# Vector engine stage order and lags in the layer-0 edge pipeline (`edges_0`)

A Trainium2 kernel in raw Bass, reviewed for correctness before it was run.

## The reference

~~~python
import numpy as np
import jax
import jax.numpy as jnp
def _softmax(x, axis=-1):
    return jax.nn.softmax(x, axis=axis)
def _gelu(x):
    return jax.nn.gelu(x, approximate=True)
def _silu(x):
    return jax.nn.silu(x)
def _sigmoid(x):
    return jax.nn.sigmoid(x)
def _layernorm(x, axis=-1, eps=1e-05):
    m = jnp.mean(x, axis=axis, keepdims=True)
    v = jnp.var(x, axis=axis, keepdims=True)
    return (x - m) / jnp.sqrt(v + eps)
def _scatter_add(tgt, idx, src, axis=0):
    return tgt.at[idx].add(src)
def _segment_sum(src, seg, n):
    return jax.ops.segment_sum(src, seg, n)
kernel_name = 'mk_gnn_preln_d2_gnn_r8_c17546'
def setup_inputs(seed: int=0):
    np.random.seed(seed)
    _w = jnp.asarray
    def _rec_inputs():
        import jax
        import jax.numpy as jnp
        _gk = jax.random.key(seed)
        x = -8.776e-05 + 1 * jax.random.normal(jax.random.fold_in(_gk, 1), (6250, 256), jnp.float32)
        src = jax.random.randint(jax.random.fold_in(_gk, 2), (100000,), 0, 6250, jnp.int32)
        dst = jax.random.randint(jax.random.fold_in(_gk, 3), (100000,), 0, 6250, jnp.int32)
        _o = jnp.argsort(dst, stable=True)
        src = src[_o]
        dst = dst[_o]
        edge_attr_64 = 0.000151818 + 1.00006 * jax.random.normal(jax.random.fold_in(_gk, 12), (100000, 64), jnp.float32)
        edge_type_6 = jax.random.randint(jax.random.fold_in(_gk, 14), (100000,), 0, 6, jnp.int32)
        edge_weight = jax.random.uniform(jax.random.fold_in(_gk, 15), (100000,), jnp.float32, 0.0, 4.99999)
        node_type_3 = jax.random.randint(jax.random.fold_in(_gk, 16), (6250,), 0, 3, jnp.int32)
        return (x, src, dst, edge_attr_64, edge_type_6, edge_weight, node_type_3)
    x, src, dst, edge_attr_64, edge_type_6, edge_weight, node_type_3 = _rec_inputs()
    def _L0_gnn_setup():
        import jax, jax.numpy as jnp
        import numpy as np
        H = 256
        R = 64
        N = 2500
        E = 40000
        CUTOFF_LO = 0.0
        CUTOFF_UP = 5.0
        LN_EPS = 1e-05
        def _layernorm(x, g, b):
            mu = jnp.mean(x, axis=-1, keepdims=True)
            var = jnp.var(x, axis=-1, keepdims=True)
            return (x - mu) * jax.lax.rsqrt(var + LN_EPS) * g + b
        def _cosine_cutoff(r):
            c = 0.5 * (jnp.cos(r * (jnp.pi / CUTOFF_UP)) + 1.0)
            return c * (r < CUTOFF_UP).astype(r.dtype)
        key = jax.random.key(seed)
        ks = jax.random.split(key, 16)
        def xavier(k, shape):
            fan_in, fan_out = (shape[1], shape[0])
            lim = np.sqrt(6.0 / (fan_in + fan_out))
            return jax.random.uniform(k, shape, jnp.float32, -lim, lim)
        x = jax.random.normal(ks[0], (N, H), jnp.float32)
        edge_index = jax.random.randint(ks[1], (2, E), 0, N, jnp.int64)
        edge_weight = jax.random.uniform(ks[2], (E,), jnp.float32, 0.0, CUTOFF_UP)
        edge_attr = jax.random.normal(ks[3], (E, R), jnp.float32)
        return {'x': x, 'edge_index': edge_index, 'edge_weight': edge_weight, 'edge_attr': edge_attr, 'ln_g': jnp.ones((H,), jnp.float32), 'ln_b': jnp.zeros((H,), jnp.float32), 'Wq': xavier(ks[4], (H, H)), 'bq': jnp.zeros((H,), jnp.float32), 'Wk': xavier(ks[5], (H, H)), 'bk': jnp.zeros((H,), jnp.float32), 'Wv': xavier(ks[6], (H, H)), 'bv': jnp.zeros((H,), jnp.float32), 'Wo': xavier(ks[7], (H, H)), 'bo': jnp.zeros((H,), jnp.float32), 'Wdk': xavier(ks[8], (H, R)), 'bdk': jnp.zeros((H,), jnp.float32), 'Wdv': xavier(ks[9], (H, R)), 'bdv': jnp.zeros((H,), jnp.float32)}
    _L0_gnn_all = _L0_gnn_setup()
    _L0_gnn_in = {k: v for k, v in _L0_gnn_all.items() if k in ('ln_g', 'ln_b', 'Wq', 'bq', 'Wk', 'bk', 'Wv', 'bv', 'Wo', 'bo', 'Wdk', 'bdk', 'Wdv', 'bdv')}
    del _L0_gnn_all
    def _L1_gnn_setup():
        import jax, jax.numpy as jnp
        import numpy as np
        N, E, D, T, R, H = (6250, 50000, 256, 3, 6, 4)
        DK = D // H
        OUT = H * DK
        LN_EPS = 1e-05
        key = jax.random.key(seed)
        ks = jax.random.split(key, 16)
        std = 0.02
        f32 = jnp.float32
        inp = {'x': jax.random.normal(ks[0], (N, D), f32), 'Wk': jax.random.normal(ks[1], (T, D, OUT), f32) * std, 'bk': jnp.zeros((T, OUT), f32), 'Wq': jax.random.normal(ks[2], (T, D, OUT), f32) * std, 'bq': jnp.zeros((T, OUT), f32), 'Wv': jax.random.normal(ks[3], (T, D, OUT), f32) * std, 'bv': jnp.zeros((T, OUT), f32), 'Wa': jax.random.normal(ks[4], (T, OUT, OUT), f32) * std, 'ba': jnp.zeros((T, OUT), f32), 'rel_pri': jnp.ones((R, H), f32), 'rel_att': jax.random.normal(ks[5], (R, H, DK, DK), f32) * (1.0 / np.sqrt(DK)), 'rel_msg': jax.random.normal(ks[6], (R, H, DK, DK), f32) * (1.0 / np.sqrt(DK)), 'skip': jnp.ones((T,), f32), 'ln_g': jnp.ones((T, OUT), f32), 'ln_b': jnp.zeros((T, OUT), f32), 'node_type': jax.random.randint(ks[7], (N,), 0, T), 'edge_src': jax.random.randint(ks[8], (E,), 0, N), 'edge_dst': jax.random.randint(ks[9], (E,), 0, N), 'edge_type': jax.random.randint(ks[10], (E,), 0, R), 'n_heads': H}
        return inp
    _L1_gnn_all = _L1_gnn_setup()
    _L1_gnn_in = {k: v for k, v in _L1_gnn_all.items() if k in ('Wk', 'bk', 'Wq', 'bq', 'Wv', 'bv', 'Wa', 'ba', 'rel_pri', 'rel_att', 'rel_msg', 'skip', 'ln_g', 'ln_b')}
    del _L1_gnn_all
    return {'x': x, 'src': src, 'dst': dst, 'edge_attr_64': edge_attr_64, 'edge_type_6': edge_type_6, 'edge_weight': edge_weight, 'node_type_3': node_type_3, 'L0_gnn_ln_g': _L0_gnn_in['ln_g'], 'L0_gnn_ln_b': _L0_gnn_in['ln_b'], 'L0_gnn_Wq': _L0_gnn_in['Wq'], 'L0_gnn_bq': _L0_gnn_in['bq'], 'L0_gnn_Wk': _L0_gnn_in['Wk'], 'L0_gnn_bk': _L0_gnn_in['bk'], 'L0_gnn_Wv': _L0_gnn_in['Wv'], 'L0_gnn_bv': _L0_gnn_in['bv'], 'L0_gnn_Wo': _L0_gnn_in['Wo'], 'L0_gnn_bo': _L0_gnn_in['bo'], 'L0_gnn_Wdk': _L0_gnn_in['Wdk'], 'L0_gnn_bdk': _L0_gnn_in['bdk'], 'L0_gnn_Wdv': _L0_gnn_in['Wdv'], 'L0_gnn_bdv': _L0_gnn_in['bdv'], 'L1_gnn_Wk': _L1_gnn_in['Wk'], 'L1_gnn_bk': _L1_gnn_in['bk'], 'L1_gnn_Wq': _L1_gnn_in['Wq'], 'L1_gnn_bq': _L1_gnn_in['bq'], 'L1_gnn_Wv': _L1_gnn_in['Wv'], 'L1_gnn_bv': _L1_gnn_in['bv'], 'L1_gnn_Wa': _L1_gnn_in['Wa'], 'L1_gnn_ba': _L1_gnn_in['ba'], 'L1_gnn_rel_pri': _L1_gnn_in['rel_pri'], 'L1_gnn_rel_att': _L1_gnn_in['rel_att'], 'L1_gnn_rel_msg': _L1_gnn_in['rel_msg'], 'L1_gnn_skip': _L1_gnn_in['skip'], 'L1_gnn_ln_g': _L1_gnn_in['ln_g'], 'L1_gnn_ln_b': _L1_gnn_in['ln_b']}
def reference(x, src, dst, edge_attr_64, edge_type_6, edge_weight, node_type_3, L0_gnn_ln_g, L0_gnn_ln_b, L0_gnn_Wq, L0_gnn_bq, L0_gnn_Wk, L0_gnn_bk, L0_gnn_Wv, L0_gnn_bv, L0_gnn_Wo, L0_gnn_bo, L0_gnn_Wdk, L0_gnn_bdk, L0_gnn_Wdv, L0_gnn_bdv, L1_gnn_Wk, L1_gnn_bk, L1_gnn_Wq, L1_gnn_bq, L1_gnn_Wv, L1_gnn_bv, L1_gnn_Wa, L1_gnn_ba, L1_gnn_rel_pri, L1_gnn_rel_att, L1_gnn_rel_msg, L1_gnn_skip, L1_gnn_ln_g, L1_gnn_ln_b):
    import jax
    import jax.numpy as jnp
    def _L0_gnn_ref(x, edge_index, edge_weight, edge_attr, ln_g, ln_b, Wq, bq, Wk, bk, Wv, bv, Wo, bo, Wdk, bdk, Wdv, bdv):
        import jax, jax.numpy as jnp
        import numpy as np
        H = 256
        R = 64
        N = 2500
        E = 40000
        CUTOFF_LO = 0.0
        CUTOFF_UP = 5.0
        LN_EPS = 1e-05
        def _layernorm(x, g, b):
            mu = jnp.mean(x, axis=-1, keepdims=True)
            var = jnp.var(x, axis=-1, keepdims=True)
            return (x - mu) * jax.lax.rsqrt(var + LN_EPS) * g + b
        def _cosine_cutoff(r):
            c = 0.5 * (jnp.cos(r * (jnp.pi / CUTOFF_UP)) + 1.0)
            return c * (r < CUTOFF_UP).astype(r.dtype)
        src = edge_index[0]
        dst = edge_index[1]
        x_norm = _layernorm(x, ln_g, ln_b)
        q = x_norm @ Wq.T + bq
        k = x_norm @ Wk.T + bk
        v = x_norm @ Wv.T + bv
        dk = jax.nn.silu(edge_attr @ Wdk.T + bdk)
        dv = jax.nn.silu(edge_attr @ Wdv.T + bdv)
        q_i = q[dst]
        k_j = k[src]
        v_j = v[src]
        attn = jnp.sum(q_i * k_j * dk, axis=1)
        attn = jax.nn.silu(attn) * _cosine_cutoff(edge_weight)
        msg = v_j * dv * attn[:, None]
        agg = jax.ops.segment_sum(msg, dst, num_segments=x.shape[0])
        out = agg @ Wo.T + bo
        return x + out
    def _L1_gnn_ref(x, Wk, bk, Wq, bq, Wv, bv, Wa, ba, rel_pri, rel_att, rel_msg, skip, ln_g, ln_b, node_type, edge_src, edge_dst, edge_type, n_heads):
        import jax, jax.numpy as jnp
        import numpy as np
        N, E, D, T, R, H = (6250, 50000, 256, 3, 6, 4)
        DK = D // H
        OUT = H * DK
        LN_EPS = 1e-05
        n, d = x.shape
        r, h = rel_pri.shape
        dk = rel_att.shape[-1]
        out_dim = h * dk
        ar = jnp.arange(n)
        def typed_linear(inp_, W, b):
            y = jnp.einsum('ni,tio->tno', inp_, W) + b[:, None, :]
            return y[node_type, ar]
        k = typed_linear(x, Wk, bk).reshape(n, h, dk)
        q = typed_linear(x, Wq, bq).reshape(n, h, dk)
        v = typed_linear(x, Wv, bv).reshape(n, h, dk)
        k_rel = jnp.einsum('nhd,rhde->rnhe', k, rel_att)
        v_rel = jnp.einsum('nhd,rhde->rnhe', v, rel_msg)
        key_e = k_rel[edge_type, edge_src]
        val_e = v_rel[edge_type, edge_src]
        att = (q[edge_dst] * key_e).sum(-1) * rel_pri[edge_type] / jnp.sqrt(jnp.float32(dk))
        seg = edge_dst * r + edge_type
        S = n * r
        amax = jax.ops.segment_max(att, seg, num_segments=S)
        amax = jax.lax.stop_gradient(jnp.where(jnp.isfinite(amax), amax, 0.0))
        ex = jnp.exp(att - amax[seg])
        denom = jax.ops.segment_sum(ex, seg, num_segments=S)
        w = ex / denom[seg]
        hsum = jax.ops.segment_sum(w[:, :, None] * val_e, seg, num_segments=S)
        cnt = jax.ops.segment_sum(jnp.ones((seg.shape[0],), x.dtype), seg, num_segments=S)
        t_rel = hsum.reshape(n, r, out_dim)
        present = cnt.reshape(n, r) > 0
        nrel = jnp.maximum(present.sum(-1), 1).astype(x.dtype)
        t = (t_rel * present[..., None].astype(x.dtype)).sum(1) / nrel[:, None]
        trans = typed_linear(t, Wa, ba)
        alpha = jax.nn.sigmoid(skip)[node_type][:, None]
        out = trans * alpha + x * (1.0 - alpha)
        mu = out.mean(-1, keepdims=True)
        var = out.var(-1, keepdims=True)
        normed = (out - mu) * jax.lax.rsqrt(var + LN_EPS) * ln_g[node_type] + ln_b[node_type]
        has_msg = present.any(-1)[:, None]
        return jnp.where(has_msg, normed, x)
    edge_index = jnp.stack([src, dst])
    h = jnp.maximum(_layernorm(x, axis=-1), 0.0)
    x = x + _L0_gnn_ref(h, edge_index, edge_weight, edge_attr_64, L0_gnn_ln_g, L0_gnn_ln_b, L0_gnn_Wq, L0_gnn_bq, L0_gnn_Wk, L0_gnn_bk, L0_gnn_Wv, L0_gnn_bv, L0_gnn_Wo, L0_gnn_bo, L0_gnn_Wdk, L0_gnn_bdk, L0_gnn_Wdv, L0_gnn_bdv)
    h = jnp.maximum(_layernorm(x, axis=-1), 0.0)
    x = x + _L1_gnn_ref(h, L1_gnn_Wk, L1_gnn_bk, L1_gnn_Wq, L1_gnn_bq, L1_gnn_Wv, L1_gnn_bv, L1_gnn_Wa, L1_gnn_ba, L1_gnn_rel_pri, L1_gnn_rel_att, L1_gnn_rel_msg, L1_gnn_skip, L1_gnn_ln_g, L1_gnn_ln_b, node_type_3, src, dst, edge_type_6, 4)
    return x
_drawn_inputs = setup_inputs
def setup_inputs(seed=0):
    import zlib
    import numpy as np
    out = dict(_drawn_inputs(seed))
    spreads = {'L0_gnn_ln_g': (1.0, 0.2),
     'L0_gnn_ln_b': (0.0, 0.1),
     'L0_gnn_bq': (0.0, 0.1),
     'L0_gnn_bk': (0.0, 0.1),
     'L0_gnn_bv': (0.0, 0.1),
     'L0_gnn_bo': (0.0, 0.33),
     'L0_gnn_bdk': (0.0, 0.1),
     'L0_gnn_bdv': (0.0, 0.1),
     'L1_gnn_bk': (0.0, 0.8),
     'L1_gnn_bq': (0.0, 0.8),
     'L1_gnn_bv': (0.0, 0.787),
     'L1_gnn_ba': (0.0, 0.1),
     'L1_gnn_rel_pri': (1.0, 0.6),
     'L1_gnn_skip': (1.0, 0.6),
     'L1_gnn_ln_g': (1.0, 0.2),
     'L1_gnn_ln_b': (0.0, 0.412)}
    factors = {'L1_gnn_Wk': 8.0, 'L1_gnn_Wq': 8.0, 'L1_gnn_rel_att': 8.0}
    for name, (base, spread) in spreads.items():
        noise = np.random.default_rng([zlib.crc32(name.encode()), seed]).standard_normal(out[name].shape)
        drawn = base * np.exp(spread * noise) if base else spread * noise
        out[name] = jnp.asarray(drawn.astype(out[name].dtype))
    for name, factor in factors.items():
        out[name] = (out[name] * factor).astype(out[name].dtype)
    return out
~~~

## The kernel before

This version passed the check below.

Parts that the change does not touch are left out, as marked.

~~~python
from contextlib import ExitStack
import numpy as np
import concourse.bass as bass
from concourse import mybir
F32 = mybir.dt.float32
F32R = mybir.dt.float32r
BF16 = mybir.dt.bfloat16
I32 = mybir.dt.int32
ALU = mybir.AluOpType
ACT = mybir.ActivationFunctionType
AX = mybir.AxisListType.X
ds = bass.ds
P = 128
N, E, D, R = 6250, 100000, 256, 64
TYPES, RELS, HEADS = 3, 6, 4
DK = D // HEADS
HALF = D // P
EPS = 1e-5
CUTOFF = 5.0
SUB = 21
SEG = SUB * RELS
PER_GROUP = 6
GROUP = SUB * PER_GROUP
GROUPS = -(-N // GROUP)
SUBS = GROUPS * PER_GROUP
NP = GROUPS * GROUP
MINI = 4
MINIS = E // MINI
PER_PART = 800
EP = P * PER_PART
REAL_PARTS = E // PER_PART
T0, T1 = 4, 3
CH0, CH1 = T0 * P, T1 * P
U = 8
BIG = 2.0 ** 100
FLOOR = -1e25
MIN_STEPS = 3
PARTS = 3
Q_ROW = 2 * D + 1
SUB_ROWS, SUB_COLS = 100, 3
BATCHES = NP // P + TYPES
NOBODY = 1 << 13
# ... lines 43 to 85 left out
def chunk_steps(eng, spare):
    return eng.value_load(spare[0:1, 0:1], min_val=0, max_val=1 << 20) + MIN_STEPS
def run_chunks(eng, steps, stages):
    most = max(lag for lag, _ in stages)
    for s in range(2 * U):
        for lag, f in stages:
            if s >= lag:
                f(Item(s // U, s % U - lag, U))
    with eng.Fori(2, steps) as i:
        for u in range(U):
            for lag, f in stages:
                f(Item(i, u - lag, U))
    for e in range(most):
        for lag, f in stages:
            if e < lag:
                f(Item(steps, e - lag, U))
def halves(ap):
    return ap.rearrange("(c p) n -> p c n", p=P)
def build(nc, x, rec, edge_feat_t, node_type, w0, out):
    with ExitStack() as top:
        def sem(name):
            return nc.alloc_semaphore(name=name)
        def sems(name, n):
            return [sem(f"{name}{k}") for k in range(n)]
        def keep(name, shape, dt=F32):
            return top.enter_context(nc.sbuf_tensor(name, shape, dt))
        def dram(name, shape, dt=F32):
            return nc.dram_tensor(name, shape, dt, kind="Internal").ap()
# ... lines 114 to 145 left out
def prepare(nc, c):
    sem = c["sem"]
    w0 = c["w0"]
    ROW = PER_PART // MINI
    with ExitStack() as ctx:
        def sb(name, shape, dt=F32):
            return ctx.enter_context(nc.sbuf_tensor(name, shape, dt))
# ... lines 153 to 196 left out
        counts_p = ctx.enter_context(nc.psum_tensor("counts_p", [GROUP, 2, TYPES], F32))
        who_p = ctx.enter_context(nc.psum_tensor("who_p", [BATCHES, P], F32))
        ends_p = ctx.enter_context(nc.psum_tensor("ends_p", [P, 2, REAL_PARTS], F32))
        row_p = [ctx.enter_context(nc.psum_tensor(f"row_p{a}", [1, SUBS], F32)) for a in range(2)]
# ... lines 201 to 211 left out
        LANE_STEP = 10
# ... lines 213 to 413 left out
def nodes_0(nc, c):
    sem, sems = c["sem"], c["sems"]
    w0 = c["w0"]
    UN = 4
    with ExitStack() as ctx:
        def sb(name, shape, dt=F32):
            return ctx.enter_context(nc.sbuf_tensor(name, shape, dt))
        def ps(name, shape):
            return ctx.enter_context(nc.psum_tensor(name, shape, F32))
# ... lines 423 to 628 left out
def edges_0(nc, c):
    sem, sems = c["sem"], c["sems"]
    w0 = c["w0"]
    with ExitStack() as ctx:
        def sb(name, shape, dt=F32):
            return ctx.enter_context(nc.sbuf_tensor(name, shape, dt))
        def ps(name, shape, dt=F32):
            return ctx.enter_context(nc.psum_tensor(name, shape, dt))
        PAIR = T0 // 2
        AHEAD = 4
        TILE_ORDER = tuple(h * PAIR + t for t in range(PAIR) for h in range(2))
        BIAS_REST = 32
# ... lines 641 to 677 left out
        LOADS = 3
        def first_of(s):
            return q_blk[s][:, 2 * D:Q_ROW]
        with nc.Block() as block:
            @block.sync
            def _(sp):
                sp.wait_ge(filled, 1)
                for h in range(2):
                    sp.dma_start(w_raw[h * R:(h + 1) * R, :], w0["w_edge"]).then_inc(w_loaded, 16)
                    for row in (h * R, h * R + BIAS_REST):
                        sp.dma_start(b_raw[row:row + 1, :], w0["b_edge"]).then_inc(w_loaded, 16)
                steps = chunk_steps(sp, c["steps0"])
                blk, k_in, first, n, at, quad, row, done = (
                    sp.alloc_register(name) for name in ("blk", "k_in", "first", "n", "at", "quad", "row", "done"))
# ... lines 692 to 694 left out
                def load(it):
                    k = it.slot(U)
                    b = sp.snap(blk, min_val=0, max_val=GROUPS)
                    sp.reg_load((first, n), c["runs0"][0:1, ds(b, 1), :])
                    sp.reg_mul(at, k_in, CH0 // MINI)
                    sp.reg_add(at, at, first)
                    sp.reg_mul(at, at, MINI)
                    edge = sp.snap(at, min_val=0, max_val=EP - CH0)
                    sp.reg_alu(quad, at, 2, ALU.logical_shift_right)
                    col = sp.snap(quad, min_val=0, max_val=(EP - CH0) // T0)
                    sp.reg_alu(row, blk, GROUPS - 1, ALU.min)
                    node = sp.snap(row, min_val=0, max_val=GROUPS - 1)
                    wait(sp, total_ready, it, U - 1)
                    sp.sem_inc(held, 1)
                    sp.dma_start(rec[k][:], c["rec_d"][ds(edge, CH0), :].rearrange("(p t) f -> p t f", t=T0)
                                 ).then_inc(loaded[k], 16)
                    sp.dma_start(feat[k][:], c["edge_feat_t"][:, :, ds(col, P)]).then_inc(loaded[k], 16)
                    sp.dma_start(q_blk[k][:], c["q0_d"][ds(node * P, P), :]).then_inc(loaded[k], 16)
                    if isinstance(it.i, int) and it.index == U:
                        w1 = c["w1"]
                        for dst, src in ((w1["w_o"][:], halves(w0["w_o"])),
                                         (w1["w_kvq1"][:], w0["w_kvq1"].rearrange("(a p) n -> p a n", p=P)),
                                         (w1["a_rel"][:], w0["a_rel"]), (w1["prior"][:], w0["prior"])):
                            sp.dma_start(dst, src).then_inc(c["w1_loaded"], 16)
                    sp.reg_mov(used[k], blk)
                    sp.reg_add(k_in, k_in, 1)
                    sp.reg_alu(done, k_in, n, ALU.is_ge)
                    sp.reg_add(blk, blk, done)
                    sp.reg_alu(blk, blk, GROUPS, ALU.min)
                    sp.reg_alu(done, 1, done, ALU.subtract)
                    sp.reg_mul(k_in, k_in, done)
                def store(it):
                    k = it.slot(U)
                    b = sp.snap(used[k], min_val=0, max_val=GROUPS)
                    wait(sp, total_ready, it)
                    sp.sem_inc(held, 1)
                    wait(sp, stored, it, 1, per=16)
                    sp.sem_inc(held, 1)
                    sp.dma_start(c["agg_xh_d"][ds(b * GROUP, GROUP), 0:D], total[k][:]).then_inc(stored, 16)
                run_chunks(sp, steps, ((0, load), (6, store)))
                sp.wait_ge(stored, Item(steps, -1, U).count(per=16))
                sp.sem_inc(held, 1)
                sp.wait_ge(c["w1_loaded"], 16 * len(c["w1"]))
            @block.gpsimd
            def _(pool):
                steps = chunk_steps(pool, c["steps0"])
                def gather(it):
                    k = it.slot(U)
                    wait_slot(pool, loaded, it, LOADS)
                    pool.sem_inc(held, 1)
                    wait(pool, qk_ready, it, AHEAD)
                    pool.sem_inc(held, 1)
                    wait(pool, msg_ready, it, AHEAD)
                    pool.sem_inc(held, 1)
                    for t in range(T0):
                        pool.indirect_dma_start(
                            kv[it.slot(AHEAD)][:, t, :], None, c["kv0_d"],
                            bass.IndirectOffsetOnAxis(ap=rec[k][:, t, 0:1].bitcast(I32), axis=0)
                        ).then_inc(gathered[k], 16)
                run_chunks(pool, steps, ((0, gather),))
            @block.scalar
            def _(act):
                steps = chunk_steps(act, c["steps0"])
                def split_lead(it):
                    k, s = it.slot(2), it.slot(U)
                    wait_slot(act, loaded, it, LOADS)
                    wait(act, gates_summed, it, 2, per=T0)
                    act.copy(lead[k][:], feat[s][:]).then_inc(lead_ready, 1)
                def hot_out(it):
                    k = it.slot(2)
                    wait(act, hotT_turned, it)
                    wait(act, qe_ready, it, 2)
                    act.copy(hotT[k][:], hotT_p[:]).then_inc(hotT_ready, 1)
                def attn_silu(it):
                    k = it.slot(2)
                    wait(act, attn_ready, it)
                    wait(act, weight_ready, it, 2)
                    act.activation(attn_act[k][:], attn[k][:], ACT.Silu).then_inc(attn_act_ready, 1)
                def gates_silu(half):
                    def f(it):
                        k = it.slot(2)
                        if half == 0:
                            wait(act, msg_ready, it, 2)
                            wait(act, attn_ready, it, 2)
                        for at in (2 * half, 2 * half + 1):
                            t = TILE_ORDER[at]
                            act.wait_ge(gates_summed, it.count(1, T0, at + 1))
                            act.activation(gates[k][:, t, :], gates_p[t][:], ACT.Silu).then_inc(gates_ready, 1)
                    return f
                def weigh_hot(it):
                    k = it.slot(2)
                    wait(act, weight_ready, it)
                    wait(act, msg_summed, it, 2)
                    for t in range(T0):
                        ins = act.activation(hot_w[k][:, t, :], hot[it.slot(4)][:, t, :], ACT.Copy,
                                             scale=weight[k][:, t:t + 1])
                    ins.then_inc(hot_w_ready, 1)
                run_chunks(act, steps, ((1, hot_out), (0, split_lead), (2, attn_silu), (1, gates_silu(1)),
                                        (2, weigh_hot), (0, gates_silu(0))))
            @block.vector
            def _(dve):
                dve.memset(b_raw[:], 0.0).then_inc(filled, 1)
                dve.memset(ones[:], 1.0).then_inc(filled, 1)
                for k in range(U):
                    dve.memset(total[k][:], 0.0).then_inc(filled, 1)
                dve.wait_ge(filled, U + 2)
                dve.tensor_copy(ones_r[:], ones[:])
                dve.tensor_copy(ident16[:], c["ident"][:])
                dve.wait_ge(w_loaded, 96)
                dve.tensor_copy(w_lead[:], w_raw[:])
                dve.tensor_copy(b_rows[:], b_raw[:]).then_inc(w_lead_ready, 1)
                dve.tensor_copy(b_lead[:], b_raw[:]).then_inc(w_lead_ready, 1)
                dve.wait_ge(w_lead_ready, 2)
                dve.tensor_tensor(w_rest[:], w_raw[:], w_lead[:], ALU.subtract).then_inc(w_ready, 1)
                for h in range(2):
                    row = slice(h * R + BIAS_REST, h * R + BIAS_REST + 1)
                    dve.tensor_tensor(b_rows[row, :], b_raw[row, :], b_lead[row, :], ALU.subtract).then_inc(w_ready, 1)
                steps = chunk_steps(dve, c["steps0"])
                def one_hot(it):
                    s = it.slot(U)
                    wait_slot(dve, loaded, it, LOADS)
                    wait(dve, hot_w_ready, it, 4)
                    dve.scalar_tensor_tensor(hot[it.slot(4)][:],
                                             c["iota"][:].rearrange("p (o n) -> p o n", o=1).to_broadcast([P, T0, GROUP]),
                                             first_of(s), rec[s][:, :, 1:2].to_broadcast([P, T0, GROUP]),
                                             ALU.add, ALU.is_equal).then_inc(hot_ready, 1)
                def same_block(it):
                    s = it.slot(U)
                    last = s if isinstance(it.i, int) and it.index == 0 else it.prev().slot(U)
                    wait(dve, total_ready, it, U)
                    dve.tensor_tensor(keep[s][:], first_of(s)[0:GROUP], first_of(last)[0:GROUP],
                                      ALU.is_equal).then_inc(keep_ready, 1)
                def q_times_k(it):
                    k, s = it.slot(2), it.slot(U)
                    wait(dve, qe_ready, it)
                    wait_slot(dve, gathered, it, T0)
                    dve.tensor_tensor(qk[k][:], qe_p[:], kv[it.slot(AHEAD)][:, :, 0:D], ALU.mult).then_inc(qk_ready, 1)
                def split_rest(it):
                    k, s = it.slot(2), it.slot(U)
                    wait(dve, lead_ready, it)
                    wait(dve, gates_summed, it, 2, per=T0)
                    dve.tensor_tensor(rest[k][:], feat[s][:], lead[k][:], ALU.subtract).then_inc(rest_ready, 1)
                def scores(it):
                    k = it.slot(2)
                    wait(dve, gates_ready, it, per=T0)
                    dve.sem_inc(held, 1)
                    wait(dve, qk_ready, it)
                    dve.sem_inc(held, 1)
                    for t in range(T0):
                        ins = dve.tensor_tensor_reduce(qk[k][:, t, :], qk[k][:, t, :], gates[k][:, t, 0:D], 1.0, 0.0,
                                                       ALU.mult, ALU.add, attn[k][:, t:t + 1])
                    ins.then_inc(attn_ready, 1)
                def add_total(it):
                    k, s = it.slot(2), it.slot(U)
                    wait(dve, keep_ready, it)
                    wait(dve, msg_summed, it)
                    wait(dve, stored, it, U, per=16)
                    wait(dve, total_ready, it, 1)
                    dve.scalar_tensor_tensor(total[s][:], total[it.prev().slot(U)][:], keep[s][:],
                                             sum_p[:, k, :], ALU.mult, ALU.add).then_inc(total_ready, 1)
                def weights(it):
                    k, s = it.slot(2), it.slot(U)
                    wait(dve, attn_act_ready, it)
                    wait(dve, hot_w_ready, it, 2)
                    dve.tensor_tensor(weight[k][:], attn_act[k][:], rec[s][:, :, 3], ALU.mult).then_inc(weight_ready, 1)
                def messages(it):
                    k, s = it.slot(2), it.slot(U)
                    wait(dve, msg_summed, it, 2)
                    dve.sem_inc(held, 1)
                    wait_slot(dve, gathered, it, T0)
                    dve.sem_inc(held, 1)
                    wait(dve, gates_ready, it, per=T0)
                    dve.sem_inc(held, 1)
                    dve.tensor_tensor(msg[k][:], kv[it.slot(AHEAD)][:, :, D:2 * D], gates[k][:, :, D:2 * D],
                                      ALU.mult).then_inc(msg_ready, 1)
                run_chunks(dve, steps, ((2, q_times_k), (2, messages), (2, scores), (0, one_hot), (0, same_block),
                                        (0, split_rest), (2, weights), (3, add_total)))
            @block.tensor
            def _(pe):
                pe.wait_ge(w_ready, 3)
                steps = chunk_steps(pe, c["steps0"])
                def turn(it):
                    wait(pe, hot_ready, it)
                    wait(pe, hotT_ready, it, 1)
                    for t in range(T0):
                        ins = pe.transpose(hotT_p[:, t, :], hot[it.slot(4)][:, t, :], ident16[:])
                    ins.then_inc(hotT_turned, 1)
                def edge_gates(it):
                    k = it.slot(2)
                    wait(pe, rest_ready, it)
                    for pair in range(PAIR):
                        for at in (2 * pair, 2 * pair + 1):
                            if not (isinstance(it.i, int) and it.index == 0):
                                pe.wait_ge(gates_ready, it.count(2, T0, at + 1))
                        tiles = [(TILE_ORDER[2 * pair + h], slice(h * R, (h + 1) * R)) for h in range(2)]
                        for t, rows in tiles:
                            pe.matmul(gates_p[t][:], ones_r[rows, :], b_rows[rows, :], start=True, stop=False)
                        for t, rows in tiles:
                            pe.matmul(gates_p[t][:], lead[k][rows, pair, :], w_lead[rows, :], start=False, stop=False)
                        for t, rows in tiles:
                            pe.matmul(gates_p[t][:], lead[k][rows, pair, :], w_rest[rows, :], start=False, stop=False)
                        for t, rows in tiles:
                            pe.matmul(gates_p[t][:], rest[k][rows, pair, :], w_lead[rows, :],
                                      start=False, stop=True).then_inc(gates_summed, 1)
                def q_of_edges(it):
                    k, s = it.slot(2), it.slot(U)
                    wait(pe, hotT_ready, it)
                    wait(pe, qk_ready, it, 1)
                    for t in range(T0):
                        for j in range(2):
                            ins = pe.matmul(qe_p[:, t, :], hotT[k][:, t, :],
                                            q_blk[s][0:GROUP, j * D:(j + 1) * D].bitcast(F32R),
                                            start=j == 0, stop=j == 1)
                    ins.then_inc(qe_ready, 1)
                def sum_messages(it):
                    k = it.slot(2)
                    wait(pe, hot_w_ready, it)
                    wait(pe, msg_ready, it)
                    wait(pe, total_ready, it, 1)
                    for t in range(T0):
                        ins = pe.matmul(sum_p[:, k, :], hot_w[k][:, t, :], msg[k][:, t, :],
                                        start=t == 0, stop=t == T0 - 1)
                    ins.then_inc(msg_summed, 1)
                run_chunks(pe, steps, ((1, edge_gates), (3, sum_messages), (1, q_of_edges), (0, turn)))
def nodes_1(nc, c):
    sem, sems = c["sem"], c["sems"]
    w0 = c["w0"]
    UN = 4
    KINDS = TYPES * HALF
    with ExitStack() as ctx:
        def sb(name, shape, dt=F32):
            return ctx.enter_context(nc.sbuf_tensor(name, shape, dt))
        def ps(name, shape):
            return ctx.enter_context(nc.psum_tensor(name, shape, F32))
        w_o, w_raw, a_raw, prior = (c["w1"][name] for name in ("w_o", "w_kvq1", "a_rel", "prior"))
        w_lead, w_rest = sb("w1_lead", [P, KINDS, 3 * D], F32R), sb("w1_rest", [P, KINDS, 3 * D], F32R)
        a_lead, a_rest = sb("a_lead", [P, HALF, RELS, P], F32R), sb("a_rest", [P, HALF, RELS, P], F32R)
        bias = sb("b_kvq", [P, TYPES, 3 * D])
        who_in = [sb(f"who_in{k}", [P, 2], I32) for k in range(UN)]
        who_out = [sb(f"who_out{k}", [P, 2], I32) for k in range(UN)]
        agg_xh = [sb(f"agg_xh{k}", [P, 2 * D]) for k in range(UN)]
        aggT = [sb(f"aggT{k}", [P, HALF, P]) for k in range(2)]
        x1h1 = [sb(f"x1h1_{k}", [P, 2 * D]) for k in range(UN)]
        x1, h1 = [t[:, 0:D] for t in x1h1], [t[:, D:2 * D] for t in x1h1]
        stat = [sb(f"stat_h1_{k}", [P, 6]) for k in range(UN)]
        mv = [sb(f"mv_h1_{k}", [P, 2]) for k in range(UN)]
        std = [sb(f"std_h1_{k}", [P, 1]) for k in range(UN)]
        rstd = [sb(f"rstd_h1_{k}", [P, 1]) for k in range(UN)]
        shift = [sb(f"shift_h1_{k}", [P, 1]) for k in range(UN)]
        hT_lead = [sb(f"hT_lead{k}", [P, HALF, P], F32R) for k in range(2)]
        hT_rest = [sb(f"hT_rest{k}", [P, HALF, P], F32R) for k in range(2)]
        kv = [sb(f"kv1{k}", [P, 2 * D]) for k in range(UN)]
        q = [sb(f"q1{k}", [P, D]) for k in range(2)]
        qT_lead = [sb(f"qT_lead{k}", [P, HALF, P], F32R) for k in range(2)]
        qT_rest = [sb(f"qT_rest{k}", [P, HALF, P], F32R) for k in range(2)]
        qrel = [sb(f"qrel{k}", [P, RELS * D]) for k in range(2)]
        agg_p = ps("agg_out_p", [P, 2, D])
        hT_p = ps("hT_p", [P, HALF, P])
        kv_p = ps("kv1_p", [P, 2 * D])
        q_p = ps("q1_p", [P, 2, D])
        PAIRS = RELS // 2
        rel_p = [ps(f"rel_p{k}", [P, 2, D]) for k in range(PAIRS)]
        aggT_p = agg_p[:, 0, :].rearrange("p (a n) -> p a n", a=HALF)
        qT_p = q_p[:, 1, :].rearrange("p (a n) -> p a n", a=HALF)
        scaled, w_lead_ready, w_ready = sem("a_rel_scaled"), sem("w1_leads"), sem("w1_split")
        bias_loaded = sem("b_kvq_loaded")
        who_in_loaded, who_out_loaded = sems("who_in_loaded", UN), sems("who_out_loaded", UN)
        gathered = sems("agg_xh_gathered", UN)
        aggT_turned, aggT_ready, out_summed = sem("aggT_turned"), sem("aggT_ready"), sem("out_summed")
        x1_ready, stat_ready, mean_ready, std_ready = sem("x1_ready"), sem("stat1"), sem("mean1"), sem("std1")
        rstd_ready, shift_ready, h1_ready = sem("rstd1"), sem("shift1"), sem("h1_ready")
        hT_turned, hT_lead_ready, hT_split = sem("hT_turned"), sem("hT_lead"), sem("hT_split")
        kv_summed, kv_ready, q_summed, q_ready = sem("kv1_summed"), sem("kv1_ready"), sem("q1_summed"), sem("q1_ready")
        qT_turned, qT_lead_ready, qT_split = sem("qT_turned"), sem("qT_lead"), sem("qT_split")
        rel_summed, rel_act, rel_dve = sem("rel_summed"), sem("rel_act"), sem("rel_dve")
        x_stored, kv_stored, rel_stored = sems("x1_stored", UN), sems("kv1_stored", UN), sems("qrel_stored", 2)
        held = sem("node1_held")
        qrel_rows = c["qrel_d"].rearrange("(n r) d -> n (r d)", r=RELS)
        def rounds(eng, sem_list, it, depth, per=16):
            if not (isinstance(it.i, int) and it.index < depth):
                if depth == UN:
                    eng.wait_ge(sem_list[it.slot(UN)], it.round(0) * per)
                else:
                    wait_pair(eng, sem_list, it)
        with nc.Block() as block:
            @block.sync
            def _(sp):
                sp.dma_start(bias[:].rearrange("p t n -> p (t n)"),
                             w0["b_kvq1"].rearrange("t (o n) -> o (t n)", o=1).to_broadcast([P, TYPES * 3 * D])
                             ).then_inc(bias_loaded, 16)
                def load_in(it):
                    k = it.slot(UN)
                    rows = ds(it.index * P, P)
                    rounds(sp, gathered, it, UN)
                    sp.sem_inc(held, 1)
                    sp.dma_start(who_in[k][:], c["who_d"][rows, :]).then_inc(who_in_loaded[k], 16)
                def load_out(it):
                    k = it.slot(UN)
                    rows = ds(it.index * P, P)
                    rounds(sp, kv_stored, it, UN)
                    sp.sem_inc(held, 1)
                    if not (isinstance(it.i, int) and it.index < UN):
                        wait_pair(sp, rel_stored, it.prev(2))
                        sp.sem_inc(held, 1)
                    sp.dma_start(who_out[k][:], c["who_d"][rows, :]).then_inc(who_out_loaded[k], 16)
                def store_x(it):
                    k = it.slot(UN)
                    rows = ds(it.index * P, P)
                    wait(sp, h1_ready, it)
                    sp.sem_inc(held, 1)
                    sp.dma_start(c["x1h1_d"][rows, :], x1h1[k][:]).then_inc(x_stored[k], 16)
                run_stages(sp, BATCHES, ((0, load_in), (5, store_x), (4, load_out)), UN)
                for k in range(UN):
                    sp.wait_ge(x_stored[k], 16 * len(range(k, BATCHES, UN)))
                    sp.wait_ge(kv_stored[k], 16 * len(range(k, BATCHES, UN)))
                for k in range(2):
                    sp.wait_ge(rel_stored[k], 16 * len(range(k, BATCHES, 2)))
            @block.gpsimd
            def _(pool):
                def gather(it):
                    k = it.slot(UN)
                    wait_slot(pool, who_in_loaded, it)
                    pool.sem_inc(held, 1)
                    wait(pool, x1_ready, it, UN)
                    pool.sem_inc(held, 1)
                    pool.indirect_dma_start(agg_xh[k][:], None, c["agg_xh_d"][0:NP, :],
                                            bass.IndirectOffsetOnAxis(ap=who_in[k][:, 0:1], axis=0)
                                            ).then_inc(gathered[k], 16)
                def scatter_kv(it):
                    k = it.slot(UN)
                    wait_slot(pool, who_out_loaded, it)
                    pool.sem_inc(held, 1)
                    wait(pool, kv_ready, it)
                    pool.sem_inc(held, 1)
                    pool.indirect_dma_start(c["kv1_d"], bass.IndirectOffsetOnAxis(ap=who_out[k][:, 1:2], axis=0),
                                            kv[k][:], None, bounds_check=NP - 1, oob_is_err=False
                                            ).then_inc(kv_stored[k], 16)
                def scatter_rel(it):
                    k = it.slot(2)
                    wait(pool, rel_act, it)
                    pool.sem_inc(held, 1)
                    wait(pool, rel_dve, it)
                    pool.sem_inc(held, 1)
                    pool.indirect_dma_start(qrel_rows, bass.IndirectOffsetOnAxis(ap=who_out[it.slot(UN)][:, 1:2], axis=0),
                                            qrel[k][:], None, bounds_check=NP - 1, oob_is_err=False
                                            ).then_inc(rel_stored[k], 16)
                run_stages(pool, BATCHES, ((0, gather), (6, scatter_kv), (7, scatter_rel)), UN)
            @block.scalar
            def _(act):
                act.copy(w_lead[:], w_raw[:]).then_inc(w_lead_ready, 1)
                act.wait_ge(scaled, RELS * HALF)
                act.copy(a_lead[:], a_raw[:]).then_inc(w_lead_ready, 1)
# ... lines 1047 to 1211 left out
def edges_1(nc, c):
    sem, sems = c["sem"], c["sems"]
    w0 = c["w0"]
    with ExitStack() as ctx:
        def sb(name, shape, dt=F32):
            return ctx.enter_context(nc.sbuf_tensor(name, shape, dt))
        def ps(name, shape, dt=F32):
            return ctx.enter_context(nc.psum_tensor(name, shape, dt))
        LANE = 32
# ... lines 1221 to 1260 left out
        LOADS, FILLS = 4, U + 5
        with nc.Block() as block:
            @block.sync
            def _(sp):
                for t in range(T1):
                    sp.dma_start(spread_head[t * LANE:(t + 1) * LANE, :, :], w0["spread_head"]).then_inc(const_loaded, 16)
                steps = chunk_steps(sp, c["steps1"])
                blk, k_in, first, n, at, row, later, done = (sp.alloc_register(name + "1") for name in (
                    "blk", "k_in", "first", "n", "at", "row", "later", "done"))
# ... lines 1270 to 1299 left out
                def store(it):
# ... lines 1301 to 1306 left out
                    sp.dma_start(c["acc_d"][ds(b * SEG, SEG), :], acc[k][:].rearrange("s h e -> s (h e)")
                                 ).then_inc(stored, 16)
                run_chunks(sp, steps, ((0, load), (7, store)))
                sp.wait_ge(stored, Item(steps, -1, U).count(per=16))
                sp.sem_inc(held, 1)
            @block.gpsimd
            def _(pool):
                pool.wait_ge(filled, FILLS)
                steps = chunk_steps(pool, c["steps1"])
                def gather(it):
                    k = it.slot(U)
# ... lines 1318 to 1326 left out
                def fade_acc(it):
# ... lines 1328 to 1331 left out
                    pool.tensor_tensor(faded[it.slot(2)][:], acc[last][:], fade[s][:].rearrange(
                        "s (h o) -> s h o", o=1).to_broadcast([SEG, HEADS, DK + 1]), ALU.mult).then_inc(faded_ready, 1)
                run_chunks(pool, steps, ((5, fade_acc), (0, gather)))
            @block.scalar
            def _(act):
                steps = chunk_steps(act, c["steps1"])
                def distances(it):
                    s, k = it.slot(U), it.slot(4)
# ... lines 1340 to 1343 left out
                def transposed_hot(it):
# ... lines 1345 to 1347 left out
                    act.activation(hotT[k][:], far[k][:], ACT.Relu, bias=c["one"][0:SEG, :],
                                   scale=-1.0 / BIG).then_inc(hotT_ready, 1)
                def weights(it):
                    k = it.slot(2)
                    wait(act, capped_ready, it)
# ... lines 1353 to 1368 left out
                def scoreT_out(it):
                    wait(act, score_turned, it)
                    wait(act, spread_ready, it, 2)
                    act.copy(scoreT[it.slot(2)][:], scoreT_p[:]).then_inc(scoreT_ready, 1)
                run_chunks(act, steps, ((4, weights), (4, weigh), (2, scoreT_out), (0, distances), (0, transposed_hot),
                                        (4, fades)))
            @block.vector
            def _(dve):
# ... lines 1377 to 1382 left out
                dve.wait_ge(filled, FILLS)
                steps = chunk_steps(dve, c["steps1"])
                def one_hot(it):
                    s = it.slot(U)
                    wait_slot(dve, loaded, it, LOADS)
                    wait(dve, summed, it, U)
                    dve.scalar_tensor_tensor(hot[s][:],
                                             c["iota"][:].rearrange("p (o n) -> p o n", o=1).to_broadcast([P, T1, SEG]),
                                             par[s][:, 1:2], rec[s][:, :, 2:3].to_broadcast([P, T1, SEG]),
                                             ALU.add, ALU.is_equal).then_inc(hot_ready, 1)
                def q_times_k(it):
                    k, s = it.slot(2), it.slot(U)
                    wait(dve, qe_ready, it)
                    wait_slot(dve, gathered, it, T1)
                    wait(dve, score_ready, it, 2)
                    dve.tensor_tensor(qk[k][:].rearrange("p t h e -> p t (h e)"), qe_p[:, 0:T1, :], kv[s][:, :, 0:D],
                                      ALU.mult).then_inc(qk_ready, 1)
                def scores(it):
                    wait(dve, qk_ready, it)
                    wait(dve, diff_ready, it, 4)
# ... lines 1403 to 1444 left out
                def add_acc(it):
# ... lines 1446 to 1448 left out
                    dve.tensor_tensor(acc[it.slot(U)][:], faded[it.slot(2)][:], sum_p[:], ALU.add).then_inc(acc_ready, 1)
                run_chunks(dve, steps, ((2, q_times_k), (3, old_peak), (4, below_peak), (2, scores), (4, cap),
                                        (3, maxima), (5, add_acc), (3, new_peak), (0, one_hot), (3, peak_drop)))
            @block.tensor
            def _(pe):
                pe.wait_ge(const_loaded, 16 * T1)
                pe.wait_ge(filled, FILLS)
                steps = chunk_steps(pe, c["steps1"])
                def q_of_edges(it):
                    k, s = it.slot(4), it.slot(U)
# ... lines 1459 to 1486 left out
                def sum_values(it):
# ... lines 1488 to 1494 left out
                    ins.then_inc(summed, 1)
                run_chunks(pe, steps, ((5, sum_values), (1, q_of_edges), (2, turn_scores), (3, peaks_of_edges),
                                       (2, spread)))
def nodes_out(nc, c):
    sem, sems = c["sem"], c["sems"]
    w0 = c["w0"]
    UN = 4
    KINDS = TYPES * HALF
    ROW = HEADS * (DK + 1)
    with ExitStack() as ctx:
        def sb(name, shape, dt=F32):
            return ctx.enter_context(nc.sbuf_tensor(name, shape, dt))
        def ps(name, shape):
            return ctx.enter_context(nc.psum_tensor(name, shape, F32))
# ... lines 1509 to 1542 left out
        PAIRS = RELS // 2
# ... lines 1544 to 1559 left out
        LANE, ROWS = 32, 96
        WEIGHTS, READY = 4, 2 + PARTS
# ... lines 1562 to 1904 left out
def kernel(**inputs):
# ... lines 1906 to 1909 left out
    for name, v in device_arrays(inputs).items():
        v = np.ascontiguousarray(v)
        arrays["in_" + name] = v
        aps[name] = nc.dram_tensor("in_" + name, v.shape, mybir.dt.from_np(v.dtype), kind="ExternalInput").ap()
    out = nc.dram_tensor("out_0", (NP, D), F32, kind="ExternalOutput").ap()
# ... lines 1915 to 1918 left out
~~~

## The change

The change re-orders the Vector engine's stages within one step of the layer-0 edge pipeline. `same_block` and `split_rest` for the newest chunk come first, so the split edge features reach TensorE sooner. `add_total` drops from three chunks behind to four, so its message sum was issued a TensorE step earlier and Vector should rarely stall on it. The remaining stages keep their relative order behind these three.

~~~diff
--- before.py
+++ after.py
@@ -866,10 +866,10 @@
                     wait(dve, gates_ready, it, per=T0)
                     dve.sem_inc(held, 1)
                     dve.tensor_tensor(msg[k][:], kv[it.slot(AHEAD)][:, :, D:2 * D], gates[k][:, :, D:2 * D],
                                       ALU.mult).then_inc(msg_ready, 1)
-                run_chunks(dve, steps, ((2, q_times_k), (2, messages), (2, scores), (0, one_hot), (0, same_block),
-                                        (0, split_rest), (2, weights), (3, add_total)))
+                run_chunks(dve, steps, ((0, same_block), (0, split_rest), (4, add_total), (2, q_times_k), (2, messages),
+                                        (2, scores), (0, one_hot), (2, weights)))
             @block.tensor
             def _(pe):
                 pe.wait_ge(w_ready, 3)
                 steps = chunk_steps(pe, c["steps0"])
~~~

## The check

The check is the build for the chip, then a run in the instruction-level simulator with its race detector on. The run must end, and the outputs must be finite and agree with the reference within bounds. The ways it can end:

A. it passes
B. a data race: two accesses to the same memory (SBUF, PSUM or DRAM) that nothing orders, a PSUM bank conflict among them
C. a semaphore race: a wait that different increments can meet, or an increment or clear that is not ordered with a wait and can change what the wait sees
D. deadlock or hang: instructions wait on each other for ever, whether the build finds the cycle, the simulator stops, or the run times out
E. NaN or inf turns up in an output or on the way
F. wrong values: finite, but they differ from the reference by more than the check allows
G. a read of memory that was never written or still holds another tile's data, or an access out of bounds
H. the build refuses the kernel: no space, an operand or instruction that the hardware rules do not allow, or a check of the builder such as low-precision accumulation
I. the chip stops the program with an error

## The review, before the run

The arithmetic is unchanged. Only Vector's program order and one lag move, so the questions are which waits the old order shared between stages and whether the new order closes a cycle. Let s be the step.

**Deadlock.**
- `split_rest(s)` waits for `lead_ready(s)`. ScalarE reaches `split_lead(s)` after finishing its step s-1 and `hot_out(s-1)`. Those need `edge_gates(s-1)`, the first item of TensorE step s, and `turn(s-1)`. Both rest on Vector work of step s-1 or earlier.
- `add_total(s-4)` waits for `msg_summed(s-4)`, which TensorE issues at step s-1. That sum waits for `total_ready(s-5)`, from Vector step s-1.
- `sum_messages(s-3)` at TensorE step s waits for `total_ready(s-4)`, which Vector now issues third in step s. `edge_gates(s-1)` precedes that wait, so the chain above is not blocked.
- `load(s)` waits for `total_ready(s-7)`, now from Vector step s-3. `store(s-6)` waits for a total from Vector step s-2. Both precede step s.
- In the epilogue `most` becomes 4 on Vector. `add_total` runs for the last four chunks, and TensorE's last sum needs only the total before it. Counts match, and there is no cycle.

**Reuse with the longer lag.**
- `sum_p` is protected: `sum_messages` waits for `total_ready` one item back.
- `keep[s]` and `total[s]` have eight slots. `same_block` waits `wait(dve, total_ready, it, U)`, and `add_total` waits for `stored` eight back.
- Loading over `rec`, `feat` and `q_blk` waits for `total_ready` of item s-7. That also covers `same_block(s-7)`, which reads the column of slot s-8.
- `qk`, `msg`, `weight` and `hot` keep their relative order and their waits.

**Reads of loaded data.**
- `one_hot` has its own `wait_slot(dve, loaded, it, LOADS)`.
- `split_rest` reads `feat[s]` after `lead_ready`. ScalarE signals that only after its own `wait_slot(act, loaded, it, LOADS)`, so it is ordered transitively.
- `weights`, at lag 2, reads `rec` after the `one_hot` of that chunk.
- `same_block` reads `first_of(s)[0:GROUP]`, which is `q_blk[s][:, 2 * D:Q_ROW]`. That column is written by `sp.dma_start(q_blk[k][:], ...).then_inc(loaded[k], 16)`. Its only wait is on `total_ready` eight items back, which says nothing about this load and is presumably skipped in the first trips.

The last item is the least trustworthy place. In the old tuple `(0, one_hot)` stood just before `(0, same_block)`, so `one_hot`'s wait for 3 × 16 on `loaded[s]` covered both. Now `same_block(s)` is the first instruction of the step and `one_hot(s)` the seventh.

Nothing at the end of step s-1 fills the gap. `one_hot(s-1)` waited on `loaded` of another slot. `weights(s-3)` waits on ScalarE work that precedes `split_lead(s)`. `gathered` concerns chunk s-3. The other operand, `first_of(last)`, is safe because `one_hot(s-1)` waited for it.

At s = 0, after the weight preparation and `chunk_steps`, Vector goes straight to the comparison while SP's load of `q_blk[0]` may be queued or in flight. At s = 8 the slot may still hold chunk 0's row, so `keep` could compare the wrong block. Even when SP runs far ahead and the bytes have landed, no semaphore orders the DMA write before the Vector read. By the Trainium skill's page "DMA: Bandwidth & Descriptors", only the full completion count means the data has landed.

The race detector should report the `q_blk` write against this read at the first chunk. If the read came before the DMA was issued, an unwritten-memory report could come first. A wrong `keep` yields finite wrong totals, but only later. Shapes, dtypes and allocations are unchanged, so the build should accept it.

Chances: A 4, B 84, C 1, D 3, E 1, F 2, G 4, H 1, I 0.

Forecast: B

## The result

The version failed with a data race.

~~~text
RaceCondition: Single-core race (core 0)
READ(q_blk0) without proper synchronization with prior op WRITE(q_blk0) that updates edge0_loaded0 to 48, but this READ only waited on edge0_loaded0 >= 0. The prior op is SDMA packets on HWDGE queue of SP (qSPDynamicHW) engines 0,1,2,3,4,5,6,7,8,9,10,11,12,13,14,15 (#226 on engine 0).
Prior Instruction I-2218 :  SP DMACopy out=[dt.float32@q_blk0_set:[[513, 128], [1, 513]], R64[SP_bcreg0_lo:SP_bcreg0_hi]] in=[dt.float32@q0_table_set:R[SP_tmp_2216][[513, 128], [1, 513]], R64[SP_bcreg0_lo:SP_bcreg0_hi]] queue=qSPDynamicHW mode=Copy oob_is_err=True cce_op=AluOpType.bypass single_packet=False ant_dge_precooked=True  update:S[edge0_loaded0]+=16
Current Instruction I-4879 : DVE TensorTensor out=[dt.float32@keep0_set:[[1, 126], [1, 1]]] in=[dt.float32@q_blk0_set+512:[[513, 126], [1, 1]], dt.float32@q_blk0_set+512:[[513, 126], [1, 1]]] op=AluOpType.is_equal  update:S[keep_ready]++1
~~~

## The repair

A later version passed the same check. Against the failing version:

~~~diff
--- before.py
+++ after.py
@@ -861,19 +861,19 @@
                     k, s = it.slot(2), it.slot(U)
                     wait(dve, msg_summed, it, 2)
                     dve.sem_inc(held, 1)
                     wait_slot(dve, gathered, it, T0)
                     dve.sem_inc(held, 1)
                     wait(dve, gates_ready, it, per=T0)
                     dve.sem_inc(held, 1)
                     dve.tensor_tensor(msg[k][:], kv[it.slot(AHEAD)][:, :, D:2 * D], gates[k][:, :, D:2 * D],
                                       ALU.mult).then_inc(msg_ready, 1)
-                run_chunks(dve, steps, ((0, same_block), (0, split_rest), (4, add_total), (2, q_times_k), (2, messages),
+                run_chunks(dve, steps, ((1, same_block), (0, split_rest), (4, add_total), (2, q_times_k), (2, messages),
                                         (2, scores), (0, one_hot), (2, weights)))
             @block.tensor
             def _(pe):
                 pe.wait_ge(w_ready, 3)
                 steps = chunk_steps(pe, c["steps0"])
                 def turn(it):
                     wait(pe, hot_ready, it)
                     wait(pe, hotT_ready, it, 1)
                     for t in range(T0):
~~~

## Why

**The fault.** `same_block` compares `first_of(s)[0:GROUP]` with `first_of(last)[0:GROUP]`, and `first_of(s)` is `q_blk[s][:, 2 * D:Q_ROW]`. SP fills that buffer with the third of its three loads on one semaphore: `sp.dma_start(q_blk[k][:], ...).then_inc(loaded[k], 16)`. `same_block` never waits on `loaded`. Its only wait is `wait(dve, total_ready, it, U)`, which concerns a total eight chunks back.

In the passing version `(0, one_hot)` stood directly before `(0, same_block)`. `one_hot` opens with `wait_slot(dve, loaded, it, LOADS)`, with `LOADS = 3`. Vector therefore passed the full count for the chunk just before it compared. The wait stood in one stage and served two.

The change put `(0, same_block)` first in the tuple and moved `(0, one_hot)` from fourth to seventh. At step 0 every stage with a lag is skipped, so the first edge instruction on Vector is `same_block` for chunk 0.

**How the message follows.**
- Both inputs are `q_blk0_set+512` and the output is `keep0_set`. Column 512 is `2 * D`. Equal operands fit only `last = s`, the branch for index 0, so this is chunk 0.
- "updates edge0_loaded0 to 48" is the third load: 3 × 16.
- "only waited on edge0_loaded0 >= 0" says that Vector had waited for nothing on that semaphore.

**The repair.** One number changes: `(1, same_block)` in place of `(0, same_block)`. At step s Vector now compares chunk s-1. Its own `one_hot` for s-1 ran in step s-1, after waiting for 48 on that slot for that round. The other operand, the row of chunk s-2, was covered by `one_hot` one step earlier still. At step 0 `same_block` does not run.

This cures the fault, since a wait for the full count now precedes the read in Vector's program order on every trip. The longer lag opens no new hole:
- `add_total` for chunk s-1 comes at step s+3, well after its `keep`.
- Slot s-2 is reloaded by `load` for chunk s+6. That load waits for `total_ready` of chunk s-1, and that total waits for `keep_ready` of chunk s-1.

The cover is still borrowed from `one_hot`. A later change of lag could remove it again. `wait_slot(dve, loaded, it, LOADS)` inside `same_block` would make the stage stand alone (not run).

**What has nothing to do with it.** `(4, add_total)` and the early `(0, split_rest)` are unchanged in the version that passes. `split_rest` also moved ahead of `one_hot`, but it waits for `lead_ready`. ScalarE raises that only after its own `wait_slot(act, loaded, it, LOADS)`.

**What stays open.** The run stopped at the first report. By the code, later chunks lack the same order, but no run shows one. Nor does the run show whether any value was read wrong.

## On a chip

Yes, on a chip the read could return bytes from before the load: the skill page "DMA: Bandwidth & Descriptors" says the data has landed only at the full semaphore count, and the code puts no wait for it before the read. Chunk 0 itself would give the same total with either finite `keep`, because it multiplies a `total` that was set to 0.0; a later chunk could wrongly keep or drop the running total. No chip run is shown.

## The review in hindsight

The forecast and the cause were both right. The deciding step was to list the `loaded` wait of each Vector stage that reads loaded data, and to find that `same_block` has none: "In the old tuple `(0, one_hot)` stood just before `(0, same_block)`, so `one_hot`'s wait for 3 × 16 on `loaded[s]` covered both." The tool's counts, 48 against 0 on `q_blk0`, match this.

The review then closed the other routes by which an order might have come about: the previous step's `one_hot`, `weights`, and `gathered`. It also separated `split_rest`, which lost the same neighbour but keeps an order through `lead_ready`. The repaired version leaves `split_rest` in place and passes, which bears this out.

One detail was left unsaid. The review said that a wrong `keep` gives wrong totals "only later", without adding that chunk 0 itself cannot show one: both operands are the same slot, and the previous `total` is zero.

## What to carry to other kernels

When stages of a hand-synchronised pipeline are reordered or given new lags, list for every stage the buffers it reads and the wait that covers each one. A stage without its own wait may be living on a neighbour's wait earlier in the same engine's program. For each such stage, check that the borrowed wait still comes first for the same chunk, starting with the first trip, where lagging stages are skipped. A wait inside the reading stage precedes that read whatever the order of the tuple, though whether the wait can be met may still depend on that order.
